# A change to a kernel

A Trainium2 kernel in raw Bass. Each change is traced through the code before it is run; then its result is given, and at the end why.

## The inputs

From the reference program:

~~~python
kernel_name = 'mk_recurrent_d2_jaxref_r8_2f5461'
~~~

The reference program's inputs, by name, type and shape:

~~~text
L0_attn_hidden_states: float32 [1, 2048, 128]
L0_attn_norm_weight: float32 [128]
L0_attn_Lambda_re: float32 [32]
L0_attn_Lambda_im: float32 [32]
L0_attn_log_step: float32 [32]
L0_attn_B_re: float32 [32, 128]
L0_attn_B_im: float32 [32, 128]
L0_attn_C_re: float32 [128, 32]
L0_attn_C_im: float32 [128, 32]
L0_attn_D: float32 [128]
L0_ffn_w_gate: float32 [352, 128]
L0_ffn_w_up: float32 [352, 128]
L0_ffn_w_down: float32 [128, 352]
L1_attn_w_attn: float32 [128, 384]
L1_attn_b_attn: float32 [384]
L1_attn_w_proj: float32 [128, 128]
L1_attn_b_proj: float32 [128]
L1_ffn_Wg: float32 [128, 8]
L1_ffn_bg: float32 [8]
L1_ffn_W1: float32 [8, 128, 512]
L1_ffn_b1: float32 [8, 512]
L1_ffn_W2: float32 [8, 512, 128]
L1_ffn_b2: float32 [8, 128]
~~~

## The kernel

This version passes the check below. Parts that the changes do not touch are left out, as marked.

~~~python
from contextlib import ExitStack
import numpy as np
import concourse.bass as bass
from concourse import mybir
F32 = mybir.dt.float32
BF16 = mybir.dt.bfloat16
I32 = mybir.dt.int32
U32 = mybir.dt.uint32
ALU = mybir.AluOpType
ACT = mybir.ActivationFunctionType
X = mybir.AxisListType.X
P = 128
L = 2048
D = 128
T = L // P
G = 4
TG = T // G
GN = L // G
S = 32
I = 352
RW = 88
NW = 2 * I // RW
BL = 16
KC = [(0, 128), (128, 128), (256, 96)]
H = 16
DH = 8
HQ = 4
V1 = DH + 1
SCALE = DH ** -0.5
NP = 3
KR = 96
RM = NP * NP * DH
E = 8
F = 512
NS = T + E - 1
LN_EPS = 1e-5
RMS_EPS = 1e-6
NF = 64
NC = L // NF
NL = 11
MAGIC = 1.5 * 2.0 ** 22
TIE = 1.0 - 2.0 ** -22
TURN = 1.5 * 2.0 ** 23
PI = float(np.pi)
BIG = 1e30
def build(nc, a, out):
    ctx = ExitStack()
    with ctx:
        def sb(name, shape, dt=F32):
            return ctx.enter_context(nc.sbuf_tensor(name, shape, dt))
        def sem(name):
            return ctx.enter_context(nc.semaphore(name))
        def dram(name, shape, dt):
            return nc.dram_tensor(name, shape, dt).ap()
        qk_scratch = dram("qk_scratch", [2, G, NP, P, GN], BF16)
        negmax_scratch = dram("negmax_scratch", [G * HQ, NP * HQ, GN], BF16)
        moe_in = dram("moe_in", [NS * P, D], F32)
        moe_out = dram("moe_out", [NS * P, D], F32)
# ... lines 59 to 66 left out
        tmp = sb("tmp", [P, T, D])
        xt = sb("xt", [P, L])
        xqt = sb("xqt", [P, L])
        st = sb("st", [P, 14, T])
# ... lines 71 to 78 left out
        mlp_mem = sb("mlp_mem", [P, 10 * I])
        sg, hb, hv, hm, hq = (mlp_mem[:, 2 * I * i:2 * I * (i + 1)].rearrange("p (b n) -> p b n", b=2) for i in range(5))
        ham = sb("ham", [P, 2, I // BL])
        hrs = sb("hrs", [P, 2, I // BL])
        hqt = sb("hqt", [P, 2, 3, P])
        bc_in = sb("bc_in", [P, 4, P])
        bt = sb("bt", [P, P])
        ct = sb("ct", [P, P])
        pw = sb("pw", [P, 5, NL])
        par = sb("par", [P, 48])
        dn = sb("dn", [P, 2, P])
        nwc = sb("nwc", [P, 1])
        rho = sb("rho", [P, GN])
        wz = sb("wz", [P, GN])
        zz = sb("zz", [P, GN])
        w2 = sb("w2", [P, GN])
        zl = sb("zl", [P, 1])
        pt = sb("pt", [P, 2, L])
        qv, qm = pt[:, 0, :], pt[:, 1, :]
        prob = pt[:, :, :].rearrange("p a (b n) -> p (a b) n", n=GN)
        watt = sb("watt", [P, 3 * D])
        wproj = sb("wproj", [P, D])
        batt = sb("batt", [P, 2])
        bvp = sb("bvp", [P, 2, P])
        wg_bg = sb("wg_bg", [P, 2, E])
        ka_mem = sb("ka_mem", [P, H * L], BF16)
        ka = ka_mem[0:KR, :].rearrange("p (h n) -> p h n", h=H)
        table, table2, skip = (ka_mem[:, 2 * L * i:2 * L * (i + 1)].bitcast(F32) for i in range(3))
        skip = skip.rearrange("p (t d) -> p t d", d=D)
        qa_mem = sb("qa_mem", [P, H * GN], BF16)
        qa = qa_mem[0:KR, :].rearrange("p (h n) -> p h n", h=H)
        fine = sb("fine", [P, 2, NF])
        coarse = sb("coarse", [P, 2, NC])
        v9 = sb("v9", [P, T, H, V1])
        qf, ot, oot = wz, zz, w2
        oo = rho[:, :].rearrange("p (t d) -> p t d", d=D)
        qp = xqt[:, 0:NP * GN].bitcast(BF16).rearrange("p (k c n) -> p k c n", k=2, c=NP)
        pmax = sb("pmax", [P, 2, HQ * TG, G])
        nmax = sb("nmax", [P, 3, HQ * TG])
        nparts = sb("nparts", [P, TG, NP, HQ], BF16)
        th, zb = xt[:, 0:F], xt[:, F:2 * F]
        nmt = sb("nmt", [NP * HQ, 2, GN], BF16)
        oden = sb("oden", [P, TG * HQ])
        lg = pt[:, 0, 0:8 * T * E].rearrange("p (i n) -> p i n", i=8)
        lsmall = sb("lsmall", [P, 8, T])
        esmall = sb("esmall", [P, 8, E])
        ecmp = xqt[:, NP * GN:NP * GN + 2 * NS * E].rearrange("p (i n) -> p i n", i=2)
        slot = sb("slot", [P, T], U32)
        eid = sb("eid", [P, NS])
# ... lines 128 to 131 left out
        bank = [ctx.enter_context(nc.psum_tensor(f"bank{i}", [P, 512], F32)) for i in range(8)]
        const_in = sem("const_in"); x_in = [sem(f"x_in{i}") for i in range(G)]; w0_in = sem("w0_in"); w1_in = sem("w1_in")
        dve_step = sem("dve_step"); pool_step = sem("pool_step"); act_step = sem("act_step")
        consts_ready = sem("consts_ready")
        var_ready = sem("var_ready"); std_ready = sem("std_ready")
        u_ready = sem("u_ready"); xq_ready = sem("xq_ready"); wq_ready = sem("wq_ready")
        angle_ready = sem("angle_ready"); sin_ready = sem("sin_ready"); bc_ready = sem("bc_ready")
        dt_ready = sem("dt_ready"); lamdt_ready = sem("lamdt_ready")
        pe_tr = sem("pe_tr"); tr_copied = sem("tr_copied")
        wtr = sem("wtr"); wtr_copied = sem("wtr_copied")
        gu_done = sem("gu_done"); sg_ready = sem("sg_ready"); h_ready = sem("h_ready")
        hscale_ready = sem("hscale_ready"); hv_ready = sem("hv_ready"); hround_ready = sem("hround_ready")
        hq_ready = sem("hq_ready"); hq_tr = sem("hq_tr"); hqt_ready = sem("hqt_ready")
        down_done = sem("down_done"); g0_ready = sem("g0_ready")
        ssm_pe = sem("ssm_pe"); ssm_dve = sem("ssm_dve")
        du_ready = sem("du_ready")
        x1_ready = sem("x1_ready"); mean_ready = sem("mean_ready"); sq_ready = sem("sq_ready"); scale_ready = sem("scale_ready"); xn_ready = sem("xn_ready"); table_ready = sem("table_ready"); fine_ready = sem("fine_ready"); dn_ready = sem("dn_ready"); z0_read = sem("z0_read"); th_ready = sem("th_ready")
        xn2_ready = sem("xn2_ready"); xn2_tr = sem("xn2_tr"); xt2_ready = sem("xt2_ready")
        qk_done = sem("qk_done"); qk_read = sem("qk_read"); parts_ready = sem("parts_ready")
        parts_stored = sem("parts_stored")
        ka_loaded = [sem(f"ka_loaded{g}") for g in range(G)]
        qa_loaded = [sem(f"qa_loaded{g}") for g in range(G)]
        v_done = sem("v_done"); v_ready = sem("v_ready"); zero_ready = sem("zero_ready"); pads_in = sem("pads_in"); qpads_in = sem("qpads_in")
        logits_done = sem("logits_done"); lshift_ready = sem("lshift_ready"); lexp_ready = sem("lexp_ready")
        onehot_ready = sem("onehot_ready"); rank_done = sem("rank_done"); slot_ready = sem("slot_ready")
        moe_zeroed = sem("moe_zeroed"); moe_scattered = sem("moe_scattered")
        s_done = sem("s_done"); max_taken = sem("max_taken")
        nparts_ready = sem("nparts_ready"); nparts_tr = sem("nparts_tr"); nmt_ready = sem("nmt_ready")
        nmt_stored = [sem(f"nmt_stored{i}") for i in range(2)]
        negmax_in = [sem(f"negmax_in{i}") for i in range(2)]
        st_done = sem("st_done"); p_ready = sem("p_ready"); pv_done = sem("pv_done")
        o_copied = sem("o_copied"); o_tr = sem("o_tr"); o_ready = sem("o_ready")
        oo_tr = sem("oo_tr"); oot_ready = sem("oot_ready"); proj_done = sem("proj_done"); s1_ready = sem("s1_ready")
        ew_in = [sem(f"ew_in{i}") for i in range(2)]
        xs_in = [sem(f"xs_in{i}") for i in range(2)]
        z_ready = sem("z_ready"); xs_tr = sem("xs_tr"); xst_ready = sem("xst_ready"); hid_done = sem("hid_done"); hid_ready = sem("hid_ready")
        y_done = sem("y_done"); ys_ready = sem("ys_ready")
        ys_stored = [sem(f"ys_stored{i}") for i in range(2)]
        y_gathered = sem("y_gathered"); gate_in = sem("gate_in"); g1_ready = sem("g1_ready")
        out_ready = sem("out_ready"); out_stored = sem("out_stored")
        block = ctx.enter_context(nc.Block())
        x_dram = a["L0_attn_hidden_states"].rearrange("b (t p) d -> p (b t) d", p=P)
        out_dram = out.rearrange("b (t p) d -> p (b t) d", p=P)
        QG = H // HQ
        units = [(g, q) for g in range(G) for q in range(QG)]
        NU = len(units)
        N_W0, N_W1 = 30, 8
        def sets_before(u):
            return sum(TG * (g + 1) for g, _ in units[:u])
        def max_steps(u):
            return [(u, i, c, j) for i in range(TG) for c in range(units[u][0] + 1) for j in range(HQ)]
        sets = [(u, kt) for u, (g, _) in enumerate(units) for kt in range(TG * (g + 1))]
        maxima, jobs = [], []
# ... lines 185 to 197 left out
        free = [s for s in range(sets_before(QG) + 2, len(sets) - 14) if jobs[s] is None]
# ... lines 199 to 203 left out
                m += 1
            jobs[free[m]] = (k, j)
            at = m
        job_set = {job: s for s, job in enumerate(jobs) if job}
        XS_START = sets_before(QG)
        @block.sync
        def _(sp):
            for i in range(G):
                sp.dma_start(x[:, TG * i:TG * i + TG, :], x_dram[:, TG * i:TG * i + TG, :]).then_inc(x_in[i], 16)
            sp.dma_start(wgu[:, 0:NW // 2, :], a["L0_ffn_w_gate"].rearrange("(c r) d -> r c d", r=RW)).then_inc(w0_in, 16)
            sp.dma_start(wgu[:, NW // 2:NW, :], a["L0_ffn_w_up"].rearrange("(c r) d -> r c d", r=RW)).then_inc(w0_in, 16)
            sp.dma_start(wd[:, :], a["L0_ffn_w_down"]).then_inc(w0_in, 16)
            for r, (one, two) in enumerate((("re", "im"), ("im", "re"), ("im", "re"), ("re", "im"))):
                rows = slice(S * r, S * r + S)
                for c, name in enumerate(("Lambda_re", "Lambda_im", "log_step")):
                    sp.dma_start(par[rows, c:c + 1], a[f"L0_attn_{name}"].rearrange("(s o) -> s o", o=1)).then_inc(w0_in, 16)
                sp.dma_start(bc_in[rows, 0, :], a[f"L0_attn_B_{one}"]).then_inc(w0_in, 16)
                sp.dma_start(bc_in[rows, 1, :], a[f"L0_attn_B_{two}"]).then_inc(w0_in, 16)
                sp.dma_start(bc_in[:, 2, rows], a[f"L0_attn_C_{one}"]).then_inc(w0_in, 16)
            row = lambda name, lo=0, hi=None: a[name][lo:hi].rearrange("(o d) -> o d", o=1)
            col = lambda name, lo=0, hi=None: a[name][lo:hi].rearrange("(d o) -> d o", o=1)
            sp.dma_start(dn[:, 0, :], row("L0_attn_D").broadcast_to([P, P])).then_inc(w0_in, 16)
            sp.dma_start(dn[:, 1, :], row("L0_attn_norm_weight").broadcast_to([P, P])).then_inc(w0_in, 16)
            sp.dma_start(nwc[:, :], col("L0_attn_norm_weight")).then_inc(w0_in, 16)
            sp.dma_start(batt[:, 0:1], col("L1_attn_b_attn", 0, D)).then_inc(w1_in, 16)
            sp.dma_start(batt[:, 1:2], col("L1_attn_b_attn", D, 2 * D)).then_inc(w1_in, 16)
            sp.dma_start(watt[:, :], a["L1_attn_w_attn"]).then_inc(w1_in, 16)
            sp.dma_start(wproj[:, :], a["L1_attn_w_proj"]).then_inc(w1_in, 16)
            sp.dma_start(wg_bg[:, 0, :], a["L1_ffn_Wg"]).then_inc(w1_in, 16)
            sp.dma_start(wg_bg[:, 1, :], row("L1_ffn_bg").broadcast_to([P, E])).then_inc(w1_in, 16)
            sp.dma_start(bvp[:, 0, :], row("L1_attn_b_attn", 2 * D, 3 * D).broadcast_to([P, P])).then_inc(w1_in, 16)
            sp.dma_start(bvp[:, 1, :], row("L1_attn_b_proj").broadcast_to([P, P])).then_inc(w1_in, 16)
            sp.dma_start(qa[RM + NP:KR, :, :], a["pad_rows"][NP:, 0:H * GN].rearrange("c (h n) -> c h n", h=H)).then_inc(pads_in, 16)
            sp.wait_ge(zero_ready, 1)
            for j in range(NS):
                sp.dma_start(moe_in[j * P:(j + 1) * P, :], zero[:, :]).then_inc(moe_zeroed, 16)
            def load_q(u):
                g, q = units[u]
                if g >= 1:
                    sp.wait_ge(st_done, sets_before(u - QG + 1) * HQ)
                for r1 in range(NP):
                    for r2 in range(NP):
                        rows = slice((NP * r1 + r2) * DH, (NP * r1 + r2 + 1) * DH)
                        sp.dma_start(qa[rows, HQ * q:HQ * q + HQ, :],
                                     qk_scratch[0, g, r1, HQ * DH * q:HQ * DH * (q + 1), :].rearrange("(h d) t -> d h t", d=DH)
                                     ).then_inc(qa_loaded[q], 16)
                sp.dma_start(qa[RM:RM + NP, HQ * q:HQ * q + HQ, :],
                             a["pad_rows"][NP:2 * NP, 0:HQ * GN].rearrange("c (h t) -> c h t", h=HQ)).then_inc(qa_loaded[q], 16)
            def negmax(u):
                g, q = units[u]
                sp.wait_ge(nmt_ready, u + 1)
                sp.dma_start(negmax_scratch[u], nmt[:, u % 2, :]).then_inc(nmt_stored[u % 2], 16)
                sp.wait_ge(nmt_stored[u % 2], 16 * (u // 2 + 1))
                sp.dma_start(qa[RM:RM + NP, HQ * q:HQ * q + HQ, :],
                             negmax_scratch[u].rearrange("(c h) t -> c h t", c=NP)).then_inc(negmax_in[u % 2], 16)
            sp.wait_ge(ssm_dve, 4 * G)
            sp.dma_start(ka[RM:KR, :, :], a["pad_rows"].rearrange("c (h t) -> c h t", h=H)).then_inc(pads_in, 16)
            for g in range(G):
                for k in range(2):
                    sp.wait_ge(parts_ready, 2 * g + k + 1)
                    sp.dma_start(qk_scratch[k, g].rearrange("c p t -> p c t"), qp[:, k, :, :]).then_inc(parts_stored, 16)
                sp.wait_ge(parts_stored, 32 * (g + 1))
                for r1 in range(NP):
                    for r2 in range(NP):
                        rows = slice((NP * r1 + r2) * DH, (NP * r1 + r2 + 1) * DH)
                        sp.dma_start(ka[rows, :, g * GN:(g + 1) * GN],
                                     qk_scratch[1, g, r2].rearrange("(h d) t -> d h t", d=DH)).then_inc(ka_loaded[g], 16)
                if g == 0:
                    for u in range(QG):
                        load_q(u)
            negmax(0)
            negmax(1)
            for u in range(NU):
                if u + QG < NU:
                    load_q(u + QG)
                if u + 2 < NU:
                    negmax(u + 2)
            for i in range(G):
                sp.wait_ge(out_ready, i + 1)
                sp.dma_start(out_dram[:, TG * i:TG * i + TG, :], x[:, TG * i:TG * i + TG, :]).then_inc(out_stored, 16)
            sp.wait_ge(out_stored, 16 * G)
        @block.gpsimd
        def _(pool):
            steps = [0]
            def link(ins):
                steps[0] += 1
                ins.then_inc(pool_step, 1)
                pool.wait_ge(pool_step, steps[0])
            pool.memset(zero[:, :], 0.0).then_inc(zero_ready, 1)
            pool.wait_ge(dn_ready, 1)
            pool.wait_ge(u_ready, T)
            link(pool.tensor_tensor(skip, up[:, :, :], dn[:, 0:1, :].broadcast_to([P, T, D]), ALU.mult))
            pool.wait_ge(fine_ready, 1)
            t3, s3 = (y.rearrange("p (a j) -> p a j", j=NF) for y in (table, table2))
            pool.tensor_tensor(t3, fine[:, 0:1, :].broadcast_to([P, NC, NF]),
                               coarse[:, 0, :].unsqueeze(2).broadcast_to([P, NC, NF]), ALU.mult).then_inc(pool_step, 1)
            pool.tensor_tensor(s3, fine[:, 1:2, :].broadcast_to([P, NC, NF]),
                               coarse[:, 1, :].unsqueeze(2).broadcast_to([P, NC, NF]), ALU.mult).then_inc(pool_step, 1)
            steps[0] += 2
            pool.wait_ge(pool_step, steps[0])
            pool.tensor_tensor(table, table, table2, ALU.subtract).then_inc(table_ready, 1)
            pool.wait_ge(pe_tr, T)
            pool.tensor_tensor(up[:, :, :], skip, xn[:, :, :], ALU.add).then_inc(du_ready, 1)
            blocks = lambda y: y.rearrange("p (k c) -> p k c", c=BL)
            spread = lambda y: y.unsqueeze(2).broadcast_to([P, I // BL, BL])
            def hidden_values(t):
                b = t % 2
                pool.wait_ge(hround_ready, t + 1)
                link(pool.tensor_tensor(hm[:, b, :], hv[:, b, :], hm[:, b, :], ALU.subtract))
                if t >= 2:
                    pool.wait_ge(hq_tr, t - 1)
                pool.tensor_tensor(blocks(hq[:, b, :]), blocks(hm[:, b, :]), spread(ham[:, b, :]), ALU.mult).then_inc(hq_ready, 1)
            for t in range(T):
                b = t % 2
                pool.wait_ge(hscale_ready, t + 1)
                if t >= 2:
                    pool.wait_ge(hq_ready, t - 1)
                pool.tensor_tensor(blocks(hv[:, b, :]), blocks(hb[:, b, :]), spread(hrs[:, b, :]), ALU.mult).then_inc(hv_ready, 1)
                if t >= 1:
                    hidden_values(t - 1)
            hidden_values(T - 1)
            pool.wait_ge(slot_ready, 1)
            pool.wait_ge(moe_zeroed, 16 * NS)
            for t in range(T):
                pool.indirect_dma_start(out=moe_in, out_offset=bass.IndirectOffsetOnAxis(ap=slot[:, t:t + 1], axis=0),
                                        in_=xn[:, t, :], in_offset=None).then_inc(moe_scattered, 16)
            w1_rows = a["L1_ffn_W1"].rearrange("e d f -> (e d) f")
            w2_rows = a["L1_ffn_W2"].rearrange("e (p c) d -> (e p) (c d)", c=4)
            b1_rows = a["L1_ffn_b1"].rearrange("e (p c) -> (e p) c", c=4)
            for j in range(NS):
                b = j % 2
                if j >= 2:
                    pool.wait_ge(y_done, j - 1)
                    pool.wait_ge(ys_ready, j - 1)
                row = bass.IndirectOffsetOnAxis(ap=widx[:, 0, j:j + 1], axis=0)
                exp = bass.IndirectOffsetOnAxis(ap=widx[:, 1, j:j + 1], axis=0)
                pool.indirect_dma_start(out=w1[:, b, :], out_offset=None, in_=w1_rows, in_offset=row).then_inc(ew_in[b], 16)
                pool.indirect_dma_start(out=w2e[:, b, :], out_offset=None, in_=w2_rows, in_offset=row).then_inc(ew_in[b], 16)
                pool.indirect_dma_start(out=b1e[:, b, :], out_offset=None, in_=b1_rows, in_offset=row).then_inc(ew_in[b], 16)
                pool.indirect_dma_start(out=b2e[:, b, :], out_offset=None, in_=a["L1_ffn_b2"], in_offset=exp).then_inc(ew_in[b], 16)
            for b in range(2):
                pool.wait_ge(ys_stored[b], 16 * ((NS - b + 1) // 2))
            for t in range(T):
# ... lines 347 to 349 left out
            for g in range(G):
                tl = slice(g * TG, (g + 1) * TG)
                pool.tensor_tensor(tmp[:, tl, :], tmp[:, tl, :], lsmall[:, 3, tl].unsqueeze(2).broadcast_to([P, TG, D]),
                                   ALU.mult).then_inc(gate_in, 1)
        @block.vector
        def _(dve):
            steps = [0]
            def link(ins):
                steps[0] += 1
                ins.then_inc(dve_step, 1)
                dve.wait_ge(dve_step, steps[0])
            def c(i, n=1):
                return par[:, i:i + n]
            def neg_mean(g, n):
                tl = slice(g * TG, (g + 1) * TG)
                link(dve.tensor_reduce(st[:, 0, tl], x[:, tl, :], X, ALU.add))
                dve.tensor_scalar(st[:, 0, tl], st[:, 0, tl], -1.0 / D, None, ALU.mult).then_inc(mean_ready, 1)
            def rsqrt(v, root, y, w, n):
                dve.wait_ge(std_ready, n)
                link(dve.reciprocal(y, root))
                link(dve.tensor_tensor(w, y, y, ALU.mult))
                link(dve.tensor_tensor(w, w, v, ALU.mult))
                link(dve.tensor_scalar(w, w, -0.5, 1.5, ALU.mult, ALU.add))
                link(dve.tensor_tensor(y, y, w, ALU.mult))
            nm, ssq, rstd, bias, rms, scale2, bias2 = (st[:, i, :] for i in (0, 1, 4, 11, 9, 12, 13))
            def rstd_of(k):
                dve.wait_ge(sq_ready, T * (k + 1))
                dve.wait_ge(mean_ready, G * (k + 1))
                dve.tensor_scalar(st[:, 2, :], ssq, 1.0 / D, LN_EPS, ALU.mult, ALU.add).then_inc(var_ready, 1)
                rsqrt(st[:, 2, :], st[:, 3, :], rstd, st[:, 5, :], 1 + 2 * k)
                return dve.tensor_tensor(bias, nm, rstd, ALU.mult)
# ... lines 381 to 383 left out
            for g in range(G):
                dve.wait_ge(x_in[g], 16)
                neg_mean(g, g)
            def quantise(src, dst, n, rows, done):
                nb = n // BL
                sc, rs = amax[0:rows, 0:nb], rsc[0:rows, 0:nb]
                s3, d3 = (y.rearrange("p (k c) -> p k c", c=BL) for y in (src, dst))
                v, m = qv[0:rows, 0:n], qm[0:rows, 0:n]
                v3 = v.rearrange("p (k c) -> p k c", c=BL)
                link(dve.tensor_reduce(sc, s3, X, ALU.max, apply_absolute_value=True))
                link(dve.tensor_scalar(sc, sc, 1.0 / 6.0, 1e-12, ALU.mult, ALU.max))
                link(dve.reciprocal(rs, sc))
                link(dve.tensor_scalar(rs, rs, TIE, None, ALU.mult))
                link(dve.tensor_tensor(v3, s3, rs.unsqueeze(2).broadcast_to([rows, nb, BL]), ALU.mult))
                link(dve.tensor_scalar(m.bitcast(I32), v.bitcast(I32), 0x7F800000, None, ALU.bitwise_and))
                link(dve.tensor_scalar(m, m, 1.0, MAGIC, ALU.max, ALU.mult))
                link(dve.tensor_tensor(v, v, m, ALU.add))
                link(dve.tensor_tensor(v, v, m, ALU.subtract))
                dve.tensor_tensor(d3, v3, sc.unsqueeze(2).broadcast_to([rows, nb, BL]), ALU.mult).then_inc(done, 1)
            dve.wait_ge(w0_in, 16 * N_W0)
            dve.tensor_tensor(dn[:, 0, :], dn[:, 0, :], dn[:, 1, :], ALU.mult).then_inc(dn_ready, 1)
# ... lines 405 to 421 left out
            def less_turns(y, w):
                link(dve.tensor_scalar(w, y, 1.0 / (2 * PI), TURN, ALU.mult, ALU.add))
                link(dve.tensor_scalar(w, w, TURN, None, ALU.subtract))
                for part in (c1, c2, c3):
                    link(dve.scalar_tensor_tensor(out=y, in0=w, scalar=-part, in1=y, op0=ALU.mult, op1=ALU.add))
# ... lines 427 to 448 left out
            for tab, size, k in ((fine, NF, 0), (coarse, NC, 6)):
                n = 1
                while n < size:
                    lo, hi = slice(0, n), slice(n, 2 * n)
                    dve.tensor_scalar(tab[:, 0, hi], tab[:, 1, lo], sn[:, k:k + 1], None, ALU.mult).then_inc(dve_step, 1)
                    dve.tensor_scalar(tab[:, 1, hi], tab[:, 0, lo], nsn[:, k:k + 1], None, ALU.mult).then_inc(dve_step, 1)
                    steps[0] += 2
                    dve.wait_ge(dve_step, steps[0])
                    for i in range(2):
                        dve.scalar_tensor_tensor(out=tab[:, i, hi], in0=tab[:, i, lo], scalar=cs[:, k:k + 1],
                                                 in1=tab[:, i, hi], op0=ALU.mult, op1=ALU.add).then_inc(dve_step, 1)
                    steps[0] += 2
                    dve.wait_ge(dve_step, steps[0])
# ... lines 462 to 488 left out
            def round_h(t):
                b = t % 2
                v, m = hv[:, b, :], hm[:, b, :]
                dve.wait_ge(hv_ready, t + 1)
                link(dve.tensor_scalar(m.bitcast(I32), v.bitcast(I32), 0x7F800000, None, ALU.bitwise_and))
                link(dve.tensor_scalar(m, m, 1.0, MAGIC, ALU.max, ALU.mult))
                dve.tensor_tensor(v, v, m, ALU.add).then_inc(hround_ready, 1)
            def residual(g):
                tl = slice(g * TG, (g + 1) * TG)
                flat = lambda y: y[:, tl, :].rearrange("p t d -> p (t d)")
                dve.wait_ge(g0_ready, g + 1)
                dve.scalar_tensor_tensor(out=flat(tmp), in0=flat(tmp), scalar=1.0, in1=bank[6 + g % 2][:, :],
                                         op0=ALU.add, op1=ALU.mult).then_inc(z0_read, 1)
                dve.wait_ge(z0_read, g + 1)
                dve.wait_ge(ssm_dve, 4 * g + 4)
                link(dve.tensor_tensor(flat(tmp), flat(tmp), flat(up), ALU.mult))
                link(dve.scalar_tensor_tensor(out=flat(x), in0=flat(tmp), scalar=0.5, in1=flat(x), op0=ALU.mult, op1=ALU.add))
                neg_mean(g, G + g)
            dve.wait_ge(table_ready, 1)
            for t in range(T):
# ... lines 509 to 516 left out
                dve.tensor_reduce(ham[:, b, :], hb[:, b, :].rearrange("p (k c) -> p k c", c=BL), X, ALU.max,
                                  apply_absolute_value=True).then_inc(h_ready, 1)
                dve.wait_ge(h_ready, t + 1)
                link(dve.tensor_scalar(ham[:, b, :], ham[:, b, :], 1.0 / 6.0, 2e-12, ALU.mult, ALU.max))
# ... lines 521 to 542 left out
            rstd_of(1).then_inc(scale_ready, 1)
            dve.memset(v9[:, :, :, DH:V1], 1.0).then_inc(v_ready, 1)
            dve.wait_ge(w1_in, 16 * N_W1)
            for g in range(G):
                for k in range(2):
# ... lines 548 to 558 left out
                    dve.wait_ge(parts_ready, n + 1)
                dve.wait_ge(v_done, g + 1)
                for i in range(TG):
                    dve.tensor_tensor(v9[:, g * TG + i, :, 0:DH],
                                      bank[6][:, i * D:(i + 1) * D].rearrange("p (h d) -> p h d", d=DH),
                                      bvp[:, 0, :].rearrange("p (h d) -> p h d", d=DH), ALU.add).then_inc(v_ready, 1)
            lgt = [lg[:, i, :].rearrange("p (t e) -> p t e", e=E) for i in range(8)]
            logit, eq, one, rank, pre, sh = lgt[0], lgt[1], lgt[2], lgt[3], lgt[4], lgt[5]
# ... lines 567 to 570 left out
            link(dve.tensor_reduce(mx, logit, X, ALU.max))
            dve.tensor_tensor(lgt[6], logit, mx.unsqueeze(2).broadcast_to([P, T, E]), ALU.subtract).then_inc(lshift_ready, 1)
            link(dve.tensor_tensor(eq, logit, mx.unsqueeze(2).broadcast_to([P, T, E]), ALU.is_equal))
            link(dve.tensor_tensor(eq, eq, misc_c[:, 8:16].unsqueeze(1).broadcast_to([P, T, E]), ALU.mult))
            link(dve.tensor_reduce(lsmall[:, 1, :], eq, X, ALU.max))
            dve.tensor_tensor(one, eq, lsmall[:, 1, :].unsqueeze(2).broadcast_to([P, T, E]), ALU.is_equal).then_inc(onehot_ready, 1)
            dve.wait_ge(lexp_ready, 1)
            link(dve.tensor_reduce(lsmall[:, 2, :], lgt[7], X, ALU.add))
# ... lines 579 to 616 left out
            taken = [0]
            def take_max(u, i, cc, j):
                n = taken[0]
                taken[0] += 1
                dve.wait_ge(s_done, n + 1)
                w = min(GN, (units[u][0] * TG + i + 1) * P - cc * GN)
                dve.tensor_reduce(pmax[:, u % 2, j * TG + i, cc:cc + 1], bank[n % 2][:, 0:w], X, ALU.max).then_inc(max_taken, 1)
            def max_parts(u):
                dve.wait_ge(max_taken, taken[0])
                neg, r = nmax[:, 0, :], nmax[:, 1, :]
                link(dve.tensor_reduce(neg, pmax[:, u % 2, :, 0:units[u][0] + 1], X, ALU.max, negate=True))
                if u >= 1:
                    dve.wait_ge(nparts_tr, u)
                pt3 = [nparts[:, :, cc, :].rearrange("p t h -> p h t") for cc in range(NP)]
                n3, r3 = (y.rearrange("p (h t) -> p h t", t=TG) for y in (neg, r))
                link(dve.tensor_copy(pt3[0], n3))
                link(dve.tensor_tensor(r3, n3, pt3[0], ALU.subtract))
                link(dve.tensor_copy(pt3[1], r3))
                dve.tensor_tensor(pt3[2], r3, pt3[1], ALU.subtract).then_inc(nparts_ready, 1)
            def copy_out(u):
                dve.wait_ge(pv_done, sets_before(u + 1))
                if u >= 1:
                    dve.wait_ge(o_tr, u)
                dve.tensor_copy(ot[:, :], bank[6][:, :]).then_inc(o_copied, 1)
            def normalise(u):
                g, q = units[u]
                dve.wait_ge(o_tr, u + 1)
                o4 = bank[7][:, :].rearrange("p (t h w) -> p t h w", t=TG, h=HQ)
                den = oden[:, :].rearrange("p (t h) -> p t h", t=TG)
                link(dve.reciprocal(den.unsqueeze(3), o4[:, :, :, DH:V1]))
                if q == 0 and g >= 1:
                    dve.wait_ge(oo_tr, g)
                for i in range(TG):
                    dst = oo[:, i, q * HQ * DH:(q + 1) * HQ * DH].rearrange("p (h d) -> p h d", d=DH)
                    dve.tensor_tensor(dst, o4[:, i, :, 0:DH], den[:, i, :].unsqueeze(2).broadcast_to([P, HQ, DH]),
                                      ALU.mult).then_inc(o_ready, 1)
            def add_bias(g):
                dve.wait_ge(proj_done, g + 1)
                dve.tensor_tensor(up[:, g * TG:(g + 1) * TG, :], bank[7][:, :].rearrange("p (t d) -> p t d", d=D),
                                  bvp[:, 1:2, :].broadcast_to([P, TG, D]), ALU.add).then_inc(s1_ready, 1)
            def expert_hidden(j):
                dve.wait_ge(th_ready, j + 1)
                if j >= 2:
                    dve.wait_ge(y_done, j - 1)
                dve.scalar_tensor_tensor(out=hid[:, j % 2, :], in0=th[:, :], scalar=1.0, in1=zb[:, :],
                                         op0=ALU.add, op1=ALU.mult).then_inc(hid_ready, 1)
            def expert_out(j):
                b = j % 2
                dve.wait_ge(y_done, j + 1)
                dve.wait_ge(ew_in[b], 64 * (j // 2 + 1))
                if j >= 2:
                    dve.wait_ge(ys_stored[b], 16 * (j // 2))
                dve.scalar_tensor_tensor(out=ys[:, b, :], in0=bank[7][:, 0:D], scalar=0.5, in1=b2e[:, b, :],
                                         op0=ALU.mult, op1=ALU.add).then_inc(ys_ready, 1)
# ... lines 671 to 693 left out
            def combine(g):
                tl = slice(g * TG, (g + 1) * TG)
                flat = lambda y: y[:, tl, :].rearrange("p t d -> p (t d)")
                dve.wait_ge(g1_ready, g + 1)
                dve.wait_ge(s1_ready, g + 1)
                link(dve.scalar_tensor_tensor(out=flat(tmp), in0=flat(xn), scalar=1.0, in1=flat(tmp), op0=ALU.add, op1=ALU.mult))
                link(dve.tensor_tensor(flat(tmp), flat(tmp), flat(up), ALU.mult))
                dve.scalar_tensor_tensor(out=flat(x), in0=flat(tmp), scalar=0.5, in1=flat(x), op0=ALU.mult, op1=ALU.add).then_inc(out_ready, 1)
# ... lines 702 to 708 left out
        def _(act):
            act.dma_start(consts[:, :, :], a["consts"].rearrange("n p d -> p n d")).then_inc(const_in, 16)
            def squares(g, n):
                act.wait_ge(mean_ready, n + 1)
                for t in range(g * TG, (g + 1) * TG):
                    act.activation(tmp[:, t, :], x[:, t, :], ACT.Square, bias=st[:, 0, t:t + 1],
                                   accum_out=st[:, 1, t:t + 1]).then_inc(sq_ready, 1)
# ... lines 716 to 734 left out
            for g in range(G):
                act.wait_ge(pe_tr, TG * (g + 1))
                act.copy(xt[:, g * GN:(g + 1) * GN], bank[g][:, :]).then_inc(tr_copied, 1)
            act.wait_ge(wtr, NW + 3)
            act.copy(wt[:, 0:I], bank[0][:, 0:I]).then_inc(wtr_copied, 1)
            act.copy(wt[:, I:2 * I], bank[1][:, 0:I]).then_inc(wtr_copied, 1)
            for cc, (_, w) in enumerate(KC):
                act.mul(wdt[0:w, cc, :], bank[2][0:w, cc * P:(cc + 1) * P], 0.5).then_inc(wtr_copied, 1)
            for g in range(G):
                act.wait_ge(pe_tr, T + TG * (g + 1))
                act.copy(xqt[:, g * GN:(g + 1) * GN], bank[4 + g][:, :]).then_inc(tr_copied, 1)
            act.wait_ge(wtr, NW + 5)
            act.mul(bt[:, :], bank[3][:, 0:P], nwc[:, 0:1]).then_inc(wtr_copied, 1)
            act.mul(ct[:, :], bank[3][:, P:2 * P], misc_c[:, 4:5]).then_inc(wtr_copied, 1)
            def hidden_copy(t):
                b = t % 2
                act.wait_ge(hq_tr, t + 1)
                if t >= 2:
                    act.wait_ge(down_done, t - 1)
                act.copy(hqt[:, b, 0:2, :], bank[4][:, 0:2 * P].rearrange("p (c n) -> p c n", n=P)).then_inc(hqt_ready, 1)
                act.copy(hqt[0:96, b, 2, :], bank[4][0:96, 2 * P:3 * P]).then_inc(hqt_ready, 1)
            def gate_tanh(g):
                act.wait_ge(down_done, TG * (g + 1))
                act.activation(tmp[:, g * TG:(g + 1) * TG, :].rearrange("p t d -> p (t d)"), bank[6 + g % 2][:, :],
                               ACT.Tanh, scale=0.5).then_inc(g0_ready, 1)
# ... lines 760 to 779 left out
            def copy_xt(g):
                act.wait_ge(xn2_tr, TG * (g + 1))
                act.copy(xt[:, g * GN:(g + 1) * GN], bank[g][:, :]).then_inc(xt2_ready, 1)
            for g in range(G):
                for t in range(g * TG, (g + 1) * TG):
# ... lines 785 to 791 left out
            def max_rows(u):
                act.wait_ge(nparts_tr, u + 1)
                if u >= 2:
                    act.wait_ge(nmt_stored[u % 2], 16 * (u // 2))
                act.copy(nmt[:, u % 2, :], bank[7][0:NP * HQ, 0:GN // 2].bitcast(BF16)).then_inc(nmt_ready, 1)
            def copy_heads(g):
                act.wait_ge(oo_tr, g + 1)
                act.copy(oot[:, :], bank[7][:, :]).then_inc(oot_ready, 1)
            def load_slots(j):
                if j >= 2:
                    act.wait_ge(xs_tr, j - 1)
                act.dma_start(xs[:, j % 2, :], moe_in[j * P:(j + 1) * P, :]).then_inc(xs_in[j % 2], 16)
            def copy_slots(j):
                act.wait_ge(xs_tr, j + 1)
                if j >= 2:
                    act.wait_ge(hid_done, j - 1)
                act.copy(xst[:, j % 2, :], bank[7][:, 0:P]).then_inc(xst_ready, 1)
                if j + 2 < NS:
                    load_slots(j + 2)
            def expert_tanh(j):
                b = j % 2
                act.wait_ge(hid_done, j + 1)
                act.wait_ge(ew_in[b], 64 * (j // 2 + 1))
                if j >= 1:
                    act.wait_ge(hid_ready, j)
                for cc in range(4):
                    act.activation(zb[:, cc * P:(cc + 1) * P], bank[7][:, cc * P:(cc + 1) * P], ACT.Identity,
                                   bias=b1e[:, b, cc:cc + 1]).then_inc(z_ready, 1)
                act.wait_ge(z_ready, 4 * (j + 1))
                act.activation(th[:, :], zb[:, :], ACT.Tanh, scale=0.5).then_inc(th_ready, 1)
            def store_out(j):
                act.wait_ge(ys_ready, j + 1)
                act.dma_start(moe_out[j * P:(j + 1) * P, :], ys[:, j % 2, :]).then_inc(ys_stored[j % 2], 16)
            max_rows(0)
            n = 0
            for s, (u, kt) in enumerate(sets):
# ... lines 828 to 832 left out
                for j in range(HQ):
                    act.wait_ge(st_done, n + 1)
                    if n >= 8:
                        act.wait_ge(pv_done, (n - 8) // HQ + 1)
                    act.activation(prob[:, n % 8, off:GN], bank[2 + j][:, off:GN], ACT.Exp).then_inc(p_ready, 1)
                    n += 1
                    if j == 1 and s >= 1 and jobs[s - 1]:
# ... lines 840 to 850 left out
            for g in range(G):
                tl = slice(g * TG, (g + 1) * TG)
                act.wait_ge(gate_in, g + 1)
                act.activation(xn[:, tl, :], tmp[:, tl, :], ACT.Tanh, scale=0.5).then_inc(g1_ready, 1)
# ... lines 855 to 857 left out
        def _(pe):
# ... lines 859 to 865 left out
            for r in range(NW):
                pe.transpose(bank[r // 4][:, (r % 4) * RW:(r % 4 + 1) * RW], wgu[:, r, :], ident[0:RW, 0:RW]).then_inc(wtr, 1)
            for cc, (k0, w) in enumerate(KC):
                pe.transpose(bank[2][0:w, cc * P:(cc + 1) * P], wd[:, k0:k0 + w], ident).then_inc(wtr, 1)
            pe.wait_ge(xq_ready, 1)
            for t in range(T):
# ... lines 872 to 877 left out
            def hidden_tr(t):
                b = t % 2
                pe.wait_ge(hq_ready, t + 1)
                if t >= 1:
                    pe.wait_ge(hqt_ready, 2 * t)
                for cc, (k0, w) in enumerate(KC):
                    ins = pe.transpose(bank[4][0:w, cc * P:(cc + 1) * P], hq[:, b, k0:k0 + w], ident)
                ins.then_inc(hq_tr, 1)
            def down(t):
                b, g = t % 2, t // TG
                pe.wait_ge(hqt_ready, 2 * (t + 1))
                if g >= 2 and t % TG == 0:
                    pe.wait_ge(z0_read, g - 1)
                for cc, (_, w) in enumerate(KC):
                    ins = pe.matmul(bank[6 + g % 2][:, (t % TG) * P:(t % TG + 1) * P], hqt[0:w, b, cc, :], wdt[0:w, cc, :],
                                    start=(cc == 0), stop=(cc == 2))
                ins.then_inc(down_done, 1)
            def ssm(t):
                g, k = t // TG, t % TG
                if k == 0:
                    if g >= 1:
                        pe.wait_ge(ssm_dve, 4 * g)
                    pe.matmul(bank[5][:, :], bt[:, :], xt[:, g * GN:(g + 1) * GN], start=True, stop=True).then_inc(ssm_pe, 1)
                elif k == 1:
                    pe.wait_ge(ssm_dve, 4 * g + 1)
                    pe.matmul(bank[5][:, :], zsum, wz[:, :], start=True, stop=True).then_inc(ssm_pe, 1)
                elif k == 2:
                    pe.wait_ge(ssm_dve, 4 * g + 3)
                    for i in range(TG):
                        ins = pe.matmul(bank[5][:, i * P:(i + 1) * P], w2[:, i * P:(i + 1) * P], ct[:, :], start=True, stop=True)
                    ins.then_inc(ssm_pe, 1)
            for t in range(T):
                b = t % 2
                if t >= 2:
                    pe.wait_ge(sg_ready, t - 1)
                    pe.wait_ge(h_ready, t - 1)
                for k in range(2):
                    ins = pe.matmul(bank[2 * b + k][:, 0:I], xqt[:, t * P:(t + 1) * P], wt[:, k * I:(k + 1) * I], start=True, stop=True)
                ins.then_inc(gu_done, 1)
                ssm(t)
                if t >= 2:
                    hidden_tr(t - 2)
                if t >= 3:
                    down(t - 3)
            hidden_tr(T - 2)
            down(T - 3)
            hidden_tr(T - 1)
            down(T - 2)
            down(T - 1)
            pe.wait_ge(h_ready, T)
            pe.wait_ge(w1_in, 16 * N_W1)
            pe.wait_ge(z0_read, G)
            def norm_tr(g):
                for t in range(g * TG, (g + 1) * TG):
                    pe.wait_ge(xn_ready, T + t + 1)
                    pe.transpose(bank[g][:, (t % TG) * P:(t % TG + 1) * P], xn[:, t, :], ident).then_inc(xn2_tr, 1)
            norm_tr(0)
            for g in range(G):
                if g + 1 < G:
                    norm_tr(g + 1)
                pe.wait_ge(xt2_ready, g + 1)
                for k in range(2):
                    n = 2 * g + k
                    if n >= 2:
                        pe.wait_ge(qk_read, n - 1)
                    pe.matmul(bank[4 + n % 2][:, :], watt[:, k * D:(k + 1) * D], xt[:, g * GN:(g + 1) * GN],
                              start=True, stop=True).then_inc(qk_done, 1)
                if g >= 1:
                    pe.wait_ge(v_ready, 1 + TG * g)
                for i in range(TG):
                    t = g * TG + i
                    ins = pe.matmul(bank[6][:, i * D:(i + 1) * D], xt[:, t * P:(t + 1) * P], watt[:, 2 * D:3 * D], start=True, stop=True)
                ins.then_inc(v_done, 1)
            for t in range(T):
                ins = pe.matmul(bank[7][:, t * E:(t + 1) * E], xt[:, t * P:(t + 1) * P], wg_bg[:, 0, :], start=True, stop=True)
            ins.then_inc(logits_done, 1)
            pe.wait_ge(onehot_ready, 1)
            pe.matmul(bank[7][:, 128:256], lower, lg[:, 2, :], start=True, stop=True)
            pe.matmul(bank[7][:, 256:384], ones, lg[:, 2, :], start=True, stop=True).then_inc(rank_done, 1)
            pe.wait_ge(slot_ready, 1)
            pe.wait_ge(pads_in, 32)
            n_max = [0]
            def max_scores(u, i, cc, j):
                g, q = units[u]
                n, h = n_max[0], HQ * q + j
                n_max[0] += 1
                w = min(GN, (g * TG + i + 1) * P - cc * GN)
                pe.wait_ge(ka_loaded[cc], 16 * NP * NP)
                pe.wait_ge(qa_loaded[q], 16 * (NP * NP + 1) * (g + 1))
                if n >= 2:
                    pe.wait_ge(max_taken, n - 1)
                diag = cc == g
                ins = pe.matmul(bank[n % 2][:, 0:w], qa[0:KR, h, i * P:(i + 1) * P], ka[0:KR, h, cc * GN:cc * GN + w],
                                start=True, stop=not diag)
                if diag:
                    ins = pe.matmul(bank[n % 2][:, w - P:w], identb[:, :], maskb[:, 0, :], start=False, stop=True)
                ins.then_inc(s_done, 1)
            def key_scores(s, j):
                u, kt = sets[s]
                g, q = units[u]
                off, h = max(0, (kt - TG * g) * P), HQ * q + j
                if kt == 0 and j == 0:
                    pe.wait_ge(negmax_in[u % 2], 16 * (u // 2 + 1))
                if s >= 1:
                    pe.wait_ge(p_ready, HQ * (s - 1) + j + 1)
                diag = kt >= TG * g
                ins = pe.matmul(bank[2 + j][:, off:GN], ka[0:KR, h, kt * P:(kt + 1) * P], qa[0:KR, h, off:GN],
                                start=True, stop=not diag)
                if diag:
                    ins = pe.matmul(bank[2 + j][:, off:off + P], identb[:, :], maskb[:, 1, :], start=False, stop=True)
                ins.then_inc(st_done, 1)
            def values(s):
                u, kt = sets[s]
                g, q = units[u]
                off = max(0, (kt - TG * g) * P)
                if kt == 0 and u >= 1:
                    pe.wait_ge(o_copied, u)
                for j in range(HQ):
                    pe.wait_ge(p_ready, HQ * s + j + 1)
                    ins = pe.matmul(bank[6][32 * j:32 * j + V1, off:GN], v9[:, kt, HQ * q + j, :], prob[:, (HQ * s + j) % 8, off:GN],
                                    start=(kt == 0), stop=(kt == TG * (g + 1) - 1), skip_group_check=True)
                ins.then_inc(pv_done, 1)
            def bank7_read(kind, n):
# ... lines 1001 to 1014 left out
            def job(kind, n):
                b = n % 2
                tiles = [slice(i * P, (i + 1) * P) for i in range(TG)]
                if kind == "max":
                    pe.wait_ge(nparts_ready, n + 1)
                    for i in range(TG):
                        ins = pe.transpose(bank[7][0:NP * HQ, i * P // 2:(i + 1) * P // 2].bitcast(BF16),
                                           nparts[:, i, :, :].rearrange("p c h -> p (c h)"), identb[:, :])
                    ins.then_inc(nparts_tr, 1)
# ... lines 1024 to 1033 left out
                elif kind == "project":
                    pe.wait_ge(oot_ready, n + 1)
                    for tl in tiles:
                        ins = pe.matmul(bank[7][:, tl], oot[:, tl], wproj[:, :], start=True, stop=True)
                    ins.then_inc(proj_done, 1)
                elif kind == "t":
                    pe.wait_ge(xs_in[b], 16 * (n // 2 + 1))
                    pe.transpose(bank[7][:, 0:P], xs[:, b, :], ident).then_inc(xs_tr, 1)
                elif kind == "h":
                    pe.wait_ge(ew_in[b], 64 * (n // 2 + 1))
                    pe.wait_ge(xst_ready, n + 1)
                    w1c = w1[:, b, :].rearrange("p (n c) -> p c n", c=4)
                    for cc, tl in enumerate(tiles):
                        ins = pe.matmul(bank[7][:, tl], w1c[:, cc, :], xst[:, b, :], start=True, stop=True)
                    ins.then_inc(hid_done, 1)
                elif kind == "y":
                    pe.wait_ge(hid_ready, n + 1)
                    for cc, tl in enumerate(tiles):
                        ins = pe.matmul(bank[7][:, 0:D], hid[:, b, tl], w2e[:, b, tl], start=(cc == 0), stop=(cc == 3))
                    ins.then_inc(y_done, 1)
# ... lines 1054 to 1076 left out
_NAMES = ["L0_attn_hidden_states", "L0_attn_norm_weight", "L0_attn_Lambda_re", "L0_attn_Lambda_im",
# ... lines 1078 to 1105 left out
def kernel(**inputs):
# ... lines 1107 to 1111 left out
    def give(name, v):
        arrays[f"in_{name}"] = v
        args[name] = nc.dram_tensor(f"in_{name}", v.shape, mybir.dt.from_np(v.dtype), kind="ExternalInput").ap()
# ... lines 1115 to 1120 left out
    out = nc.dram_tensor("out_dram", (1, L, D), F32, kind="ExternalOutput").ap()
# ... lines 1122 to 1125 left out
~~~

## The check

Each version is built for the chip and then run in the instruction-level simulator with its race detector on. The run must end, and the outputs must be finite and agree with the reference within bounds. A version can fail by a data race, a semaphore race, a deadlock, NaN or inf, wrong values, a read of memory that it has not written, or a refusal by the build. The simulator fills memory that was never written with NaN and refuses most reads of bytes that still belong to an earlier tile.

## Change 1, to the kernel above

~~~diff
--- before.py
+++ after.py
@@ -222,11 +222,12 @@
                 sp.dma_start(bc_in[:, 2, rows], a[f"L0_attn_C_{one}"]).then_inc(w0_in, 16)
             row = lambda name, lo=0, hi=None: a[name][lo:hi].rearrange("(o d) -> o d", o=1)
             col = lambda name, lo=0, hi=None: a[name][lo:hi].rearrange("(d o) -> d o", o=1)
+            by_dim = lambda name, lo, hi: a[name][lo:hi].rearrange("(h d o) -> d h o", d=DH, o=1)
             sp.dma_start(dn[:, 0, :], row("L0_attn_D").broadcast_to([P, P])).then_inc(w0_in, 16)
             sp.dma_start(dn[:, 1, :], row("L0_attn_norm_weight").broadcast_to([P, P])).then_inc(w0_in, 16)
             sp.dma_start(nwc[:, :], col("L0_attn_norm_weight")).then_inc(w0_in, 16)
-            sp.dma_start(batt[:, 0:1], col("L1_attn_b_attn", 0, D)).then_inc(w1_in, 16)
-            sp.dma_start(batt[:, 1:2], col("L1_attn_b_attn", D, 2 * D)).then_inc(w1_in, 16)
+            sp.dma_start(batt[:, 0:1], by_dim("L1_attn_b_attn", 0, D), allow_slow_non_contiguous=True).then_inc(w1_in, 16)
+            sp.dma_start(batt[:, 1:2], by_dim("L1_attn_b_attn", D, 2 * D), allow_slow_non_contiguous=True).then_inc(w1_in, 16)
             sp.dma_start(watt[:, :], a["L1_attn_w_attn"]).then_inc(w1_in, 16)
             sp.dma_start(wproj[:, :], a["L1_attn_w_proj"]).then_inc(w1_in, 16)
             sp.dma_start(wg_bg[:, 0, :], a["L1_ffn_Wg"]).then_inc(w1_in, 16)
@@ -241,12 +242,10 @@
                 g, q = units[u]
                 if g >= 1:
                     sp.wait_ge(st_done, sets_before(u - QG + 1) * HQ)
-                for r1 in range(NP):
-                    for r2 in range(NP):
-                        rows = slice((NP * r1 + r2) * DH, (NP * r1 + r2 + 1) * DH)
-                        sp.dma_start(qa[rows, HQ * q:HQ * q + HQ, :],
-                                     qk_scratch[0, g, r1, HQ * DH * q:HQ * DH * (q + 1), :].rearrange("(h d) t -> d h t", d=DH)
-                                     ).then_inc(qa_loaded[q], 16)
+                for r in range(NP):
+                    src = qk_scratch[0, g, r].rearrange("(d h) t -> d h t", h=H)[:, HQ * q:HQ * q + HQ, :]
+                    sp.dma_start(qa[NP * DH * r:NP * DH * (r + 1), HQ * q:HQ * q + HQ, :],
+                                 src.unsqueeze(0).broadcast_to([NP, DH, HQ, GN])).then_inc(qa_loaded[q], 16)
                 sp.dma_start(qa[RM:RM + NP, HQ * q:HQ * q + HQ, :],
                              a["pad_rows"][NP:2 * NP, 0:HQ * GN].rearrange("c (h t) -> c h t", h=HQ)).then_inc(qa_loaded[q], 16)
             def negmax(u):
@@ -263,11 +262,9 @@
                     sp.wait_ge(parts_ready, 2 * g + k + 1)
                     sp.dma_start(qk_scratch[k, g].rearrange("c p t -> p c t"), qp[:, k, :, :]).then_inc(parts_stored, 16)
                 sp.wait_ge(parts_stored, 32 * (g + 1))
-                for r1 in range(NP):
-                    for r2 in range(NP):
-                        rows = slice((NP * r1 + r2) * DH, (NP * r1 + r2 + 1) * DH)
-                        sp.dma_start(ka[rows, :, g * GN:(g + 1) * GN],
-                                     qk_scratch[1, g, r2].rearrange("(h d) t -> d h t", d=DH)).then_inc(ka_loaded[g], 16)
+                for r in range(NP):
+                    sp.dma_start(ka[NP * DH * r:NP * DH * (r + 1), :, g * GN:(g + 1) * GN],
+                                 qk_scratch[1, g].rearrange("c (d h) t -> (c d) h t", h=H)).then_inc(ka_loaded[g], 16)
                 if g == 0:
                     for u in range(QG):
                         load_q(u)
@@ -940,7 +937,7 @@
                     n = 2 * g + k
                     if n >= 2:
                         pe.wait_ge(qk_read, n - 1)
-                    pe.matmul(bank[4 + n % 2][:, :], watt[:, k * D:(k + 1) * D], xt[:, g * GN:(g + 1) * GN],
+                    pe.matmul(bank[4 + n % 2][:, :], watt[:, k * D:(k + 1) * D].rearrange("p (h d) -> p d h", d=DH), xt[:, g * GN:(g + 1) * GN],
                               start=True, stop=True).then_inc(qk_done, 1)
                 if g >= 1:
                     pe.wait_ge(v_ready, 1 + TG * g)
@@ -962,8 +959,8 @@
                 n, h = n_max[0], HQ * q + j
                 n_max[0] += 1
                 w = min(GN, (g * TG + i + 1) * P - cc * GN)
-                pe.wait_ge(ka_loaded[cc], 16 * NP * NP)
-                pe.wait_ge(qa_loaded[q], 16 * (NP * NP + 1) * (g + 1))
+                pe.wait_ge(ka_loaded[cc], 16 * NP)
+                pe.wait_ge(qa_loaded[q], 16 * (NP + 1) * (g + 1))
                 if n >= 2:
                     pe.wait_ge(max_taken, n - 1)
                 diag = cc == g
~~~

### Trace

1. The hunks in order.
 - Hunk 1 adds the lambda `by_dim` and changes the source of two DMAs into `batt[:, 0:1]` and `batt[:, 1:2]`, still on `w1_in`. Both gain `allow_slow_non_contiguous=True`.
 - Hunk 2, `load_q`: nine DMAs of 8 rows into `qa` become three of 24 rows, with a broadcast source from `qk_scratch[0, g, r]`, on `qa_loaded[q]`.
 - Hunk 3: nine DMAs of 8 rows into `ka` become three of 24 rows, sourced from `qk_scratch[1, g]`, on `ka_loaded[g]`.
 - Hunk 4: the stationary operand of the Q/K matmul into `bank[4 + n % 2]` becomes a column-permuted view of `watt`.
 - Hunk 5: the two waits in `max_scores` use new counts.

2. Hunk 4 sets the channel order, so it is traced before its consumers. Before, output partition m was weight column m, which is h*8 + d. The view `.rearrange("p (h d) -> p d h", d=DH)` has shape [128, 8, 16] with element steps 8-per-h and 1-per-d. Column m in iteration order is m = d*16 + h, taken from weight column h*8 + d. First: m=0 is (d 0, h 0). m=1 is column 8 (h 1). m=17 is column 9. Last: m=127 is column 127. Every column appears once. For k=1 the base is column 128, still inside `watt` [P, 384].

3. Is the operand legal? Its partitions come from dim 0, with 128 of them stepping one row, and later dims are element steps inside the row, which is the form the Trainium skill gives on its SBUF page for engine operands. It has two free dims, 128 elements in all. The kernel already uses a strided stationary operand, `w1c[:, cc, :]` with step 4, but none with two free dims that cannot merge. The encoding allows up to a 4-D pattern. Whether the builder counts the columns as a product is not visible. This remains a small open risk.

4. Does the bias follow the same order? `by_dim` reads `"(h d o) -> d h o"` with d=8 and o=1, so h=16 and the shape is [8, 16, 1]. Flat element m = d*16 + h is bias h*8 + d. The destination `batt[:, 0:1]` has 128 partitions of one element, filled in that order. Partition 17 receives bias 9, matching weight column 9 in step 2. For K the slice D to 2D gives the same order.

5. The two sides of that DMA have different shapes, [128, 1] against [8, 16, 1], with 128 elements each. The destination takes its partitions from dim 0 alone, and the source is in DRAM. The source's last moving dim steps 8 elements, so each descriptor carries 4 bytes, slow but few. The printed code holds no earlier DMA with unequal ranks that proves acceptance. The keyword is also new. The Trainium skill does not say what the builder asks here, so this stays a build risk without evidence of a refusal.

6. `w1_in` gets the same eight increments: two `batt`, `watt`, `wproj`, two `wg_bg`, two `bvp`. `N_W1` is 8, so 128 still means all have landed.

7. The scratch. `qk_scratch[k, g].rearrange("c p t -> p c t")` is written from `qp[:, k, :, :]` unchanged, so partition p of the scratch is now d*16 + h. The parts are made in lines partly left out. They handle channels per partition through `bank` and `batt`; a per-partition order is invisible to them unless some other per-channel constant enters, and none is printed.

8. `ka`, hunk 3. Originally row (3*r1 + r2)*8 + d, head h, held part r2, channel (h, d). The new source `"c (d h) t -> (c d) h t"` with h=16 gives d=8. Can c and d merge? The step of c is 128*512 = 65536 elements and the step of d is 16*512 = 8192. Since 8*8192 = 65536, the merge is exact. The shape is [24, 16, 512], equal to `ka[24r:24r+24, :, g*512:(g+1)*512]`. For r=0: row 0 is c 0, d 0; row 8 is c 1, d 0. For r=1: row 24 is c 0, matching r1=1, r2=0. For r=2: row 71 is c 2, d 7, the old row for r1=2, r2=2. Rows 72 to 95 stay with the pads (RM = 72, KR = 96).

9. `qa`, hunk 2. Originally row (3*r1 + r2)*8 + d held part r1. Now `src` is `"(d h) t -> d h t"` with h=16, shape [8, 16, 512], sliced to heads 4q to 4q+3, hence [8, 4, 512]. `unsqueeze(0).broadcast_to([NP, DH, HQ, GN])` repeats it three times. The destination is 24 rows by 4 by 512. For r=1: rows 24 to 31, 32 to 39 and 40 to 47 all take part 1, d 0 to 7. For q=3 the heads are 12 to 15. All match the old content.

10. Does repeating source elements break a DMA? Only a destination may not name an element twice; a source may repeat, as the DMA page of the Trainium skill states. The leading 3 confines the transfer to at most three engines. The descriptors number 24 runs of 4 KiB, about 8 per engine, far below 65,535. The rank mismatch (3 against 4 dims) is the same question as step 5: the destination keeps partitions in dim 0, so no later dim steps partitions.

11. Semaphore counts. `ka_loaded[g]` now gets three DMAs, 48, and `pe.wait_ge(ka_loaded[cc], 16 * NP)` waits 48. `qa_loaded[q]` gets three plus one pad DMA per load, 64. For unit g the wait is 64*(g+1): 64, 128, 192, 256 for g = 0 to 3. Each q loads once per g, so every wait is met only by all DMAs so far. Can a later load's early increments fill an earlier wait? The load for g+1 is issued only after `sp.wait_ge(st_done, sets_before(u - QG + 1) * HQ)`, which requires the previous unit's score matmuls; those follow its `max_scores` waits through the chain via `negmax`. The boundary is kept.

12. Were any waits removed? The removed blocks contain only DMAs. `parts_stored` at 32*(g+1) still precedes the `ka` loads, and the `st_done` guard still precedes `qa` overwrites. `ka` aliases `table` and `skip`, and `sp.wait_ge(ssm_dve, 4 * G)` before the loop is untouched. The pad rows of `qa` at 72 to 74 are written by their own DMA, disjoint from 0 to 71, and `negmax` rewrites them after `nmt_ready`, as printed.

13. Other readers. V uses `watt[:, 2 * D:3 * D]` and `bvp` in the old order, and `v9` splits it `(h d)`, consistent. `key_scores` and `max_scores` read `qa` and `ka` by head and row, whose content is unchanged, so the contraction order and rounding match. A per-q wait on `qa_loaded` elsewhere is not printed.

14. Weighing: permutation, bias, scratch views, row mapping and counts all agree. The riskiest new access is the broadcast `qa` load; its mapping closes with `"(d h) t -> d h t"` against the permuted `watt` view, and its order with `pe.wait_ge(qa_loaded[q], 16 * (NP + 1) * (g + 1))`. What remains is a possible builder refusal of unequal DMA ranks or of the two-free-dim stationary view, for which no printed line speaks. The forecast is a pass.

Verdict before the run: it passes the check (chance of passing: 82 in 100).

### Result

The version was refused by the build.

~~~text
AssertionError: matmul: the stationary operand (lhsT) lowers to [[384, 128], [1, 8], [8, 16]], which must be a [K, M] pattern with exactly one free dimension (got 3 dims including the partition dim); slice or rearrange lhsT so its free dims merge (the compiler back end: "RHS AP can only have one free dimension")
  line 1119, in kernel: build(nc, args, out)
  line 854, in build: @block.tensor
  line 940, in _: pe.matmul(bank[4 + n % 2][:, :], watt[:, k * D:(k + 1) * D].rearrange("p (h d) -> p d h", d=DH), xt[:, g * GN:(g + 1) * GN],
~~~

## Trying a fix

The build refuses the stationary operand of the Q/K matmul: [[384, 128], [1, 8], [8, 16]] has two free dims where exactly one is allowed. The 384 is the row of `watt`, 128 its partitions. Hunk 4's `.rearrange("p (h d) -> p d h", d=DH)` makes d step 1 for 8 and h step 8 for 16; merging them would need d to step 8 * 16 = 128. Step 3 had this form open only as a small risk. The repair must supply the same d-major columns at one step. Splitting by d would start outputs at partition 16, off the 32-partition tiles. A Vector copy can use both free dims, and `bt` and `ct` are [P, P] F32, last read in print by `ssm`. Overwriting them needs all 3 * G `ssm_pe` increments; the matmul needs a wait on the copies.

~~~diff
--- before.py
+++ after.py
@@ -148,5 +148,5 @@
         x1_ready = sem("x1_ready"); mean_ready = sem("mean_ready"); sq_ready = sem("sq_ready"); scale_ready = sem("scale_ready"); xn_ready = sem("xn_ready"); table_ready = sem("table_ready"); fine_ready = sem("fine_ready"); dn_ready = sem("dn_ready"); z0_read = sem("z0_read"); th_ready = sem("th_ready")
         xn2_ready = sem("xn2_ready"); xn2_tr = sem("xn2_tr"); xt2_ready = sem("xt2_ready")
-        qk_done = sem("qk_done"); qk_read = sem("qk_read"); parts_ready = sem("parts_ready")
+        qk_done = sem("qk_done"); qk_read = sem("qk_read"); parts_ready = sem("parts_ready"); wqk_ready = sem("wqk_ready")
         parts_stored = sem("parts_stored")
         ka_loaded = [sem(f"ka_loaded{g}") for g in range(G)]
@@ -541,4 +541,8 @@
             dve.memset(v9[:, :, :, DH:V1], 1.0).then_inc(v_ready, 1)
             dve.wait_ge(w1_in, 16 * N_W1)
+            dve.wait_ge(ssm_pe, 3 * G)
+            for k, wqk in enumerate((bt, ct)):
+                dve.tensor_copy(wqk[:, :].rearrange("p (d h) -> p d h", h=H),
+                                watt[:, k * D:(k + 1) * D].rearrange("p (h d) -> p d h", d=DH)).then_inc(wqk_ready, 1)
             for g in range(G):
                 for k in range(2):
@@ -930,4 +934,5 @@
                     pe.transpose(bank[g][:, (t % TG) * P:(t % TG + 1) * P], xn[:, t, :], ident).then_inc(xn2_tr, 1)
             norm_tr(0)
+            pe.wait_ge(wqk_ready, 2)
             for g in range(G):
                 if g + 1 < G:
@@ -938,5 +943,5 @@
                     if n >= 2:
                         pe.wait_ge(qk_read, n - 1)
-                    pe.matmul(bank[4 + n % 2][:, :], watt[:, k * D:(k + 1) * D].rearrange("p (h d) -> p d h", d=DH), xt[:, g * GN:(g + 1) * GN],
+                    pe.matmul(bank[4 + n % 2][:, :], (bt, ct)[k][:, :], xt[:, g * GN:(g + 1) * GN],
                               start=True, stop=True).then_inc(qk_done, 1)
                 if g >= 1:
~~~

The stationary operand is now a whole [P, P] tensor with one free dim, holding the same d-major columns that `by_dim` and the scratch expect. `ssm_pe` reaches exactly 12, so the copies follow every read by `ssm`, and `wqk_ready` at 2 orders the matmuls. No SBUF is added, one semaphore is. Remaining risks are a left-out use of `bt` or `ct`, and the simulator's treatment of the unequal-rank DMAs, which the refused build left unrun. A pass is likely. Chance of passing: 80 in 100.

The patched version passed the check.

The run confirms that the two Vector copies into `bt` and `ct`, held behind `ssm_pe` at 3 * G and ahead of the matmuls by `wqk_ready`, cure the fault for the check; the patched version was not run on a chip. The change's d-major order and fewer DMAs stay. Given up is the matmul's direct read of `watt`: the first one now waits for the copies. No hunk is proven alone.

## Why change 1 failed

The rule that decides the case comes from the build's message: a matmul's stationary operand must be a [K, M] pattern with one free dimension. Two free dims merge only when the outer step equals the inner step times the inner count, and a swap of h and d cannot satisfy that, whichever k or g is traced. Before the change the slice `watt[:, k * D:(k + 1) * D]` had a single free dim of step 1.

On a chip. The build refuses this version, so no program exists and nothing reaches a chip.

The trace in hindsight. Step 3 went wrong. It saw the right operand and wrote that the two free dims "cannot merge", then let it through because the partitions come from dim 0 and "The encoding allows up to a 4-D pattern". That general limit on a tensor pattern was taken as the limit for the stationary operand, without asking whether this operand may take less. Step 14 then kept the refusal only as a remaining possibility.

The printed code gave a hint: other stationary operands have one free dim, `w1c[:, cc, :]` with its step of 4 included, and so do flat slices such as `hid[:, b, tl]`. That is no proof of a rule, so certainty needed the builder's own.

Steps 5 and 10 left the DMAs' unequal ranks open; the patched version keeps those DMAs and passes, so that was no fault. In step 11, the sentence deriving the load order from "the previous unit's score matmuls" is loose: the guard counts `st_done` through unit u - QG, whose head group is the same q.

To carry over. When a change rearranges a matmul's stationary operand in place, write out its [step, count] pairs and check that all free dims merge into one; a permutation such as "(h d)" to "d h" does not, and this builder refuses it.
